# Windowed cross-attention layer with layer norms and a quantised feed-forward block

A Trainium2 kernel in raw Bass, and a series of changes to it. Each change is traced through the code, then its result is given.

The first phase steps through 16 batches. PE forms projections, scores and weighted sums, ACT does exponentials and leading parts, DVE does row maxima, rotations and layer-norm moments, Pool does remainders and bias, and SP issues the loads, staging copies and stores. The residual stream `x_res` is stored to `x1_scratch`, and four increments of `a_done` separate this phase from the next, whose buffers reuse the same SBUF bytes. The second phase runs 8 tiles of 512 tokens through a rounded first matrix and Gelu, keeps two hidden tiles on chip and spills six. The third phase rounds the hidden values, multiplies by the second matrix and adds bias and residual. Explicit semaphore counts, mostly derived from the batch or tile index, order all engines.

## The inputs

The reference program's inputs, by name, type and shape:

~~~text
x: float32 [16, 256, 512]
ctx_1024: float32 [16, 256, 512]
L0_xattn_wq: float32 [512, 512]
L0_xattn_wk: float32 [512, 512]
L0_xattn_wv: float32 [512, 512]
L0_xattn_wo_w: float32 [512, 512]
L0_xattn_wo_b: float32 [512]
L0_ffn_W_in: float32 [512, 2048]
L0_ffn_b_in: float32 [2048]
L0_ffn_W_out: float32 [2048, 512]
L0_ffn_b_out: float32 [512]
~~~

## The kernel

This version passes the check below. Parts that the changes do not touch are left out, as marked.

~~~python
from contextlib import ExitStack
import numpy as np
import concourse.bass as bass
from concourse import mybir
ACT = mybir.ActivationFunctionType
ALU = mybir.AluOpType
AX_X = mybir.AxisListType.X
F32 = mybir.dt.float32
F32R = mybir.dt.float32r
BF16 = mybir.dt.bfloat16
F16 = mybir.dt.float16
I32 = mybir.dt.int32
ABSMAX = bass.bass_isa.ReduceOp.absmax
P = 128
NB, S, D = 16, 256, 512
H, DK = 16, 32
FF = 2048
TOK = NB * S
KC = D // P
NC4 = H // KC
WINDOW = 128
STACK = P // DK
MROW = 3 * DK
VW = DK + 1
GW = NC4 * VW
FC = FF // P
TT = 512
NT = TOK // TT
SUB = TT // P
KEPT = 2
SPILT = NT - KEPT
EPS = 1e-5
SCORE_SCALE = float(np.sqrt(DK))
CONSTS = 3
TABLES = 5
QMIN = 1e-8
MAGIC = 1.5 * 2.0 ** 23
NEG = float(np.finfo(np.float32).min)
RSQRT_SEED = float(0x5F3759DF)
LN_ST = 7
LN_SC = 14
# ... lines 42 to 55 left out
def build(nc, t):
# ... lines 57 to 59 left out
    x1_d = nc.dram_tensor("x1_scratch", [TOK, D], F32, kind="Internal").ap()
# ... lines 61 to 63 left out
    hid_d = nc.dram_tensor("hidden_scratch", [SPILT * FC, P, TT], F32, kind="Internal").ap()
    win_rows = t["winT"].rearrange("(j p) d -> j p d", p=P)
    wout_rows = t["wout"].rearrange("(j p) d -> j p d", p=P)
    with ExitStack() as ctx:
        def sem(name):
            return ctx.enter_context(nc.semaphore(name))
        def sb(name, shape, dt=F32, where=ctx):
            return where.enter_context(nc.sbuf_tensor(name, shape, dt))
# ... lines 72 to 113 left out
        bn = sb("bn", [P, 2, 2, 6], F32, pa)
        mv = sb("mv", [P, 2, 2, 2], F32, pa)
        veps = sb("veps", [P, 2], F32, pa)
        rstd = sb("rstd", [P, 2], F32, pa)
        nt_t = sb("nt_t", [P, 2], F32, pa)
        nmr = sb("nmr", [P, 2], F32, pa)
        veps2 = sb("veps2", [P, 2 * NB], F32, pa)
        nt_t2 = sb("nt_t2", [P, 2 * NB], F32, pa)
        dmax = sb("dmax", [P, 2 * NB], F32, pa)
        w_s = sb("w_s", [P, 4], F32, pa)
        pa.close()
        pb = ExitStack()
        wout_int = sb("wout_int", [P, FC, D], BF16, pb)
        h_kept = sb("h_kept", [P, KEPT * FC, TT], F32, pb)
        xq = sb("xq", [P, 2, SUB, D], F32, pb)
        qT_hi = sb("qT_hi", [P, 2, KC, TT], BF16, pb)
        qT_lo = sb("qT_lo", [P, 2, KC, TT], BF16, pb)
        h_ring = sb("h_ring", [P, 4, TT], F32, pb)
        wo_raw = sb("wo_raw", [P, 2, D], F32, pb)
        b_out = sb("b_out", [P, D], F32, pb)
        hmax = sb("hmax", [P, NT * FC], F32, pb)
        x_a = sb("x_a", [P, 2 * NB], F32, pb)
        x_b = sb("x_b", [P, 2 * NB], F32, pb)
        g_scale = sb("g_scale", [P, FC], F32, pb)
        wout_amax = sb("wout_amax", [P, FC], F32, pb)
        wout_pow = sb("wout_pow", [P, FC], F32, pb)
        wout_man = sb("wout_man", [P, FC], F32, pb)
        wp_s = sb("wp_s", [P, 2, 4], F32, pb)
        h_int = sb("h_int", [P, 4, TT], F32, pb)
        g_hi = sb("g_hi", [P, 4, TT], F16, pb)
        g_lo = sb("g_lo", [P, 4, TT], F16, pb)
        o_out = sb("o_out", [P, 2, D], F32, pb)
        pb.close()
        bank = [ctx.enter_context(nc.psum_tensor(f"bank{i}", [P, 512], F32)) for i in range(8)]
# ... lines 148 to 177 left out
        bset, bset_pool = sem("bset"), sem("bset_pool")
        z_done, z_round, qt_mm, qt_hi, qt_lo = (sem(n) for n in ("z_done", "z_round", "qt_mm", "qt_hi", "qt_lo"))
        h_mm, gelu_done, hmax_done = sem("h_mm"), sem("gelu_done"), sem("hmax_done")
        h_out = [sem(f"h_out{i}") for i in range(4)]
        wo_chain = sem("wo_chain")
        cset, cset_pool = sem("cset"), sem("cset_pool")
        h_in = [sem(f"h_in{i}") for i in range(4)]
        xc_in = [sem(f"xc_in{i}") for i in range(2)]
        xc_b = sem("xc_b")
        hint_done, g_done, ghi_done, glo_done, y_mm, y_done = (
            sem(n) for n in ("hint_done", "g_done", "ghi_done", "glo_done", "y_mm", "y_done"))
        y_out = [sem(f"y_out{i}") for i in range(2)]
        ROPE_OPS = 6
        WQ_OPS = 7
        WO_OPS = 8
        LN2_OPS = 5
        STAGED = 16 * (STACK - 1)
        SLOT = {"k": 0, "q": 1}
        ORDER = [NC4 * c + i for i in range(NC4) for c in range(KC)]
        def steps(e, step):
            step(0, 0, False, False, True, True)
            step(1, 1, False, True, True, True)
            with e.Fori(1, NB // 2 - 1) as i:
                step(2 * i, 0, True, True, True, True)
                step(2 * i + 1, 1, True, True, True, True)
            step(NB - 2, 0, True, True, True, False)
            step(NB - 1, 1, True, True, False, False)
        def wait(e, s, value):
            if isinstance(value, int) and value <= 0:
                return
            e.wait_ge(s, value)
        def chain(e, s, base, separate=False):
            n = [0]
            def link(ins):
# ... lines 212 to 218 left out
        def rsqrt_seed(dve, link, v, r):
            link(dve.tensor_scalar(r.bitcast(I32), v.bitcast(I32), 1, None, ALU.logical_shift_right))
            link(dve.tensor_scalar(r.bitcast(I32), r.bitcast(I32), -1.0, RSQRT_SEED, ALU.mult, ALU.add))
# ... lines 222 to 227 left out
        def apart(e):
            e.sem_inc(passed, 1)
# ... lines 230 to 236 left out
        def _(sp):
            def load_ctx(j):
                wait(sp, c_lo, 2 * j)
                sp.dma_start(ctx_raw[:], ctx_cols[:, :, bass.ds(j * S, S)]).then_inc(ctx_in, 16)
            def load_xln(j):
                wait(sp, xt_mm, 2 * j)
                sp.dma_start(x_ln[:], x_rows[bass.ds(j, 1)].rearrange("o p s d -> p (o s) d")).then_inc(xln_in, 16)
            def load_xres(j):
                wait(sp, x1_out, 16 * j)
                apart(sp)
                wait(sp, y2_done, 2 * j)
                sp.dma_start(x_res[:], x_rows[bass.ds(j, 1)].rearrange("o p s d -> p (o s) d")).then_inc(xres_in, 16)
            def store_x1(j):
                sp.wait_ge(res_done, 2 * j + 2)
                sp.dma_start(x1_rows[bass.ds(j, 1)].rearrange("o p s d -> p (o s) d"), x_res[:]).then_inc(x1_out, 16)
            def load_win(j):
                wait(sp, wq_chain, WQ_OPS * j)
                sp.dma_start(w_raw[:], win_rows[bass.ds(j, 1)].rearrange("o p d -> p (o d)")).then_inc(win_in, 16)
            def stage_group(n, j, i):
                rows = slice(DK * i, DK * (i + 1))
                if i == 0:
                    sp.wait_ge(lo_done[n], 2 * (j + 1))
                    apart(sp)
                wait(sp, stacked[n], NC4 * j + i)
                for r, part in enumerate({"k": (part_hi, part_lo, part_hi), "q": (part_hi, part_hi, part_lo)}[n]):
                    sp.dma_start(stage[DK * r:DK * (r + 1), SLOT[n]], part[n][rows].bitcast(F32)).then_inc(stage_in[n], 16)
            wsrc = {n: t[n].rearrange("(c p) e -> p c e", p=P) for n in ("wk", "wq", "wv", "wo")}
            load_xln(0)
            sp.dma_start(ident[:], t["c_ident"]).then_inc(ident_in, 16)
            load_ctx(0)
            for n in ("wk", "wq", "wv"):
                sp.dma_start(weight_stage[n], wsrc[n]).then_inc(w_in[n], 16)
            sp.dma_start(rope[:].rearrange("p a b s -> p a (b s)"), t["c_rope"]).then_inc(c_in, 16)
            sp.dma_start(mask[:], t["c_mask"]).then_inc(c_in, 16)
            sp.dma_start(sel[:], t["c_sel"]).then_inc(c_in, 16)
            sp.dma_start(wo_b[:], t["wo_b"]).then_inc(c_in, 16)
            sp.dma_start(b_in[:], t["b_in"]).then_inc(c_in, 16)
            load_xln(1)
            load_ctx(1)
# ... lines 276 to 285 left out
            stage_group("k", 0, 3)
            def step(b, has_o, has_proj, has_xt, has_next):
                stage_group("q", b, 2)
                if has_o:
                    load_xres(b - 1)
                stage_group("q", b, 3)
                if has_xt:
                    load_xln(b + 2)
                if has_proj:
                    stage_group("k", b + 1, 0)
                    stage_group("k", b + 1, 1)
                    stage_group("q", b + 1, 0)
                    stage_group("k", b + 1, 2)
                if has_next:
                    load_ctx(b + 3)
                if has_proj:
                    stage_group("q", b + 1, 1)
                    stage_group("k", b + 1, 3)
                    load_win(b + 1)
                if has_o:
                    store_x1(b - 1)
            step(0, False, True, True, True)
            step(1, True, True, True, True)
            with sp.Fori(1, NB // 2 - 2) as i:
                step(2 * i, True, True, True, True)
                step(2 * i + 1, True, True, True, True)
            for b in range(NB - 4, NB):
                step(b, True, b + 1 < NB, b + 2 < NB, b + 3 < NB)
            load_xres(NB - 1)
            store_x1(NB - 1)
            sp.wait_ge(x1_out, 16 * NB)
            sp.wait_ge(a_done, 4)
            sp.dma_start(b_out[:], t["b_out"]).then_inc(b_out_in, 16)
            def load_xq(n, par):
                wait(sp, qt_mm, n - 1)
                sp.dma_start(xq[:, par], x1_tiles[bass.ds(n, 1)].rearrange("o p u d -> p (o u) d")).then_inc(b_in_sem[par], 16)
            def load_wout(j, par):
                wait(sp, wo_chain, WO_OPS * (j - 1))
                sp.dma_start(wo_raw[:, par], wout_rows[bass.ds(j, 1)].rearrange("o p d -> p (o d)")).then_inc(wo_raw_in[par], 16)
            def store_hidden(n):
                for f in range(FC):
                    sp.wait_ge(gelu_done, FC * n + f + 1)
                    sp.dma_start(hid_d[bass.ds(FC * n + f, 1)].rearrange("o p t -> p (o t)"), h_ring[:, f % 4]).then_inc(h_out[f % 4], 16)
            def tile_b(n, par, spilt, more):
                load_wout(2 * n, 0)
                load_wout(2 * n + 1, 1)
                if spilt:
                    store_hidden(n)
                if more:
                    load_xq(n + 2, par)
            load_xq(0, 0)
            load_xq(1, 1)
            tile_b(0, 0, True, True)
            tile_b(1, 1, True, True)
            with sp.Fori(1, SPILT // 2) as i:
                tile_b(2 * i, 0, True, True)
                tile_b(2 * i + 1, 1, True, True)
            for n in range(SPILT, NT):
                tile_b(n, n % 2, False, n + 2 < NT)
            def load_xc(i, par, tile):
                wait(sp, qt_mm, NT)
                wait(sp, y_done, SUB * (i - 1))
                sp.dma_start(xq[:, par], x1_tiles[bass.ds(tile, 1)].rearrange("o p u d -> p (o u) d")).then_inc(xc_in[par], 16)
            def store_y(i, tile):
                for u in range(SUB):
                    sp.wait_ge(y_done, SUB * i + u + 1)
                    sp.dma_start(out_tiles[bass.ds(tile, 1), :, u].rearrange("o p d -> p (o d)"), o_out[:, u % 2]).then_inc(y_out[u % 2], 16)
            load_xc(0, 0, SPILT)
            load_xc(1, 1, SPILT + 1)
# ... lines 355 to 361 left out
            for q in y_out:
                sp.wait_ge(q, 16 * NT * SUB // 2)
        @block.tensor
        def _(pe):
# ... lines 366 to 393 left out
            def qk_tile(j, which, half):
# ... lines 395 to 405 left out
                for a in range(2):
                    e = slice((2 * half + a) * P, (2 * half + a + 1) * P)
                    for c in range(KC):
                        mm = split3(dst[:, a * S:(a + 1) * S], (w_hi[w][:, c, e], w_lo[w][:, c, e]),
                                    (src[0][:, c], src[1][:, c]), c == 0, c == KC - 1)
                mm.then_inc(qk_mm[which], 1)
            def o_products(j, has_proj):
                for s in range(2):
# ... lines 414 to 498 left out
            LAG = 2
            def step(b, par, has_c, has_o, has_proj, has_xt):
                tiles = [[] for _ in range(H // 2)]
                if has_proj:
                    tiles[0] += [lambda: qk_tile(b + 1, "k", 0)]
                    tiles[1] += [lambda: qk_tile(b + 1, "k", 1)]
                    tiles[2] += [lambda: x_transposes(b + 1, 0), lambda: x_transposes(b + 1, 1)]
                if has_o:
                    tiles[2] += [lambda: o_transposes(b - 1, 0), lambda: o_transposes(b - 1, 1)]
                if has_proj:
                    tiles[3] += [lambda: qk_tile(b + 1, "q", 0)]
                    tiles[4] += [lambda: qk_tile(b + 1, "q", 1)]
                    tiles[5] += [lambda: v_tile(b + 1, 0)]
                    tiles[6] += [lambda: v_tile(b + 1, 1, range(2))]
                    tiles[7] += [lambda: v_tile(b + 1, 1, range(2, KC))]
                for n in range(H):
                    scores(b, n)
                    if n % 2:
                        for tile in tiles[n // 2]:
                            tile()
                heavy = o_products(b - 1, has_proj) if has_o else iter(())
                for _ in range(4):
                    next(heavy, None)
                max_transposes(b)
                for _ in range(2):
                    next(heavy, None)
                for n in range(H + LAG):
                    if n < H:
                        scores_t(b, n)
                    next(heavy, None)
                    if n >= LAG:
                        weighted(b, par, n - LAG)
                assert next(heavy, "none") == "none"
                w_transposes(b, has_proj)
# ... lines 533 to 540 left out
            def q_transposes(n, par):
                for u in range(SUB):
                    pe.wait_ge(z_round, SUB * n + u + 1)
                    if u == 0:
                        wait(pe, qt_lo, KC * n)
                        wait(pe, qt_hi, KC * n)
                    for c in range(KC):
                        mm = pe.transpose(bank[4 + c][:, u * P:(u + 1) * P], xq[:, par, u, c * P:(c + 1) * P], ident[:])
                mm.then_inc(qt_mm, 1)
            def hidden_chunk(n, par, f):
                if f == 0:
# ... lines 552 to 558 left out
                mm.then_inc(h_mm, 1)
            def tile_b(n, par, more):
                for f in range(FC):
                    hidden_chunk(n, par, f)
                    if f == 9 and more:
                        q_transposes(n + 1, 1 - par)
# ... lines 565 to 572 left out
            pe.wait_ge(wo_chain, WO_OPS * FC)
            pe.wait_ge(gelu_done, FC * NT)
            def tile_c(i, par):
                wait(pe, y_done, SUB * (i - 1))
                for f in range(FC):
                    pe.wait_ge(ghi_done, FC * i + f + 1)
                    pe.wait_ge(glo_done, FC * i + f + 1)
                    for u in range(SUB):
                        for part in (g_hi, g_lo):
                            mm = pe.matmul(bank[4 * par + u][:], part[:, f % 4, u * P:(u + 1) * P], wout_int[:, f],
                                           start=f == 0 and part is g_hi, stop=f == FC - 1 and part is g_lo)
                    mm.then_inc(y_mm, 1)
# ... lines 585 to 590 left out
        def _(act):
            def split_hi(which, j):
                act.wait_ge(rope_step[which], ROPE_OPS * (j + 1))
                wait(act, stage_in[which], STAGED * NC4 * j)
                act.copy(part_hi[which][:], roped[:]).then_inc(hi_done[which], 1)
            def ctx_hi(j):
                act.wait_ge(ctx_in, 16 * (j + 1))
                wait(act, v_mm, 2 * j)
                act.copy(cT_hi[:], ctx_raw[:]).then_inc(c_hi, 1)
            def norm1(j):
                act.wait_ge(ln1_chain, LN_SC * (j + 1))
                for s in range(2):
                    act.activation(x_ln[:, s], x_ln[:, s], ACT.Identity, bias=nmr[:, s:s + 1],
                                   scale=rstd[:, s:s + 1]).then_inc(ln1_norm, 1)
            def lead(src, s, done):
                act.copy(t_hi[:, :, s * P:(s + 1) * P], src[s][:].rearrange("p (c t) -> p c t", c=KC)).then_inc(done, 1)
            def xt_lead(j, s):
                act.wait_ge(xt_mm, 2 * j + s + 1)
                lead(q_bank, s, xt_hi)
            def ot_lead(j, s, has_q):
                act.wait_ge(ot_mm, 2 * j + s + 1)
                if s == 0 and has_q:
                    act.wait_ge(qk_mm["q"], 2 * (j + 3))
                lead(pv_bank, s, ot_hi)
            def v_copy(j, par, s):
                act.wait_ge(v_mm, 2 * j + s + 1)
                act.copy(v_sb[:, par, s, :, 0:DK], kv_bank[s][:].rearrange("p (h d) -> p h d", h=H)).then_inc(v_done, 1)
            def centre(j, s):
                if s == 0:
                    act.wait_ge(ln2_chain, LN2_OPS * (j + 1) - 1)
                    wait(act, dmax_done, 2 * j)
                act.activation(rt[:, s].rearrange("p c t -> p (c t)"), x_res[:, s], ACT.Identity, bias=mv[:, 1, s, 0:1], scale=-1.0).then_inc(y2_done, 1)
            def max_copy(b, i):
                act.wait_ge(mT_mm, b + 1)
                act.copy(q_st[MROW:P, i::NC4, :],
                         pv_bank[1][MROW:P, 0:S].rearrange("p (o t) -> p o t", o=1).to_broadcast([P - MROW, KC, S])).then_inc(mT_done, 1)
            def stack_q(j, i):
                act.wait_ge(stage_in["q"], STAGED * (NC4 * j + i + 1))
                wait(act, st_mm, H * (j - 1) + KC * (i + 1))
                act.copy(q_st[0:MROW, i::NC4, :], stage[0:MROW, SLOT["q"]]).then_inc(stacked["q"], 1)
            def softmax_exp(b, n):
                act.wait_ge(st_mm, H * b + n + 1)
                wait(act, pv_mm, H * b + n - 3)
                act.activation(probs[:, n % 4].rearrange("p k q -> p (k q)"), ring[n % 2][:], ACT.Exp,
                               scale=SCORE_SCALE).then_inc(exp_done, 1)
            act.wait_ge(xln_in, 16)
            norm1(0)
# ... lines 638 to 640 left out
            def weight_hi(n):
                act.wait_ge(w_in[n], 16)
                act.copy(w_hi[n][:], weight_stage[n]).then_inc(w_hi_done, 1)
            for n in ("wk", "wq", "wv"):
                weight_hi(n)
            split_hi("k", 0)
            split_hi("q", 0)
            weight_hi("wo")
            v_copy(0, 0, 0)
            v_copy(0, 0, 1)
            ctx_hi(1)
            stack_q(0, 0)
            stack_q(0, 1)
            def step(b, par, has_c, has_o, has_proj, has_xt):
                stack_q(b, 2)
                if has_c:
                    centre(b - 2, 0)
                    centre(b - 2, 1)
                if has_proj:
                    norm1(b + 1)
                if has_proj:
                    xt_lead(b + 1, 0)
                    xt_lead(b + 1, 1)
                stack_q(b, 3)
                if has_proj:
                    split_hi("k", b + 1)
                if has_o:
                    ot_lead(b - 1, 0, has_proj)
                    ot_lead(b - 1, 1, has_proj)
                if has_proj:
                    v_copy(b + 1, 1 - par, 0)
                    v_copy(b + 1, 1 - par, 1)
                max_copy(b, 0)
                for n in range(H):
                    softmax_exp(b, n)
                    if n in (1, 3, 5):
                        max_copy(b, (n + 1) // 2)
                    if n == 4 and has_proj:
                        split_hi("q", b + 1)
                    if n == 8 and has_xt:
                        ctx_hi(b + 2)
                    if n == 13 and has_proj:
                        stack_q(b + 1, 0)
                act.wait_ge(wt_mm, b + 1)
                act.copy(win_int[:, :, bass.ds(b * P, P)],
                         q_bank[0][:].bitcast(BF16)[:, 0:D].rearrange("p (c f) -> p c f", c=KC)).then_inc(wt_done, 1)
                if has_proj:
                    stack_q(b + 1, 1)
# ... lines 689 to 699 left out
            def scale_tile(n, par):
                act.wait_ge(b_in_sem[par], 8 * n + (16 if par == 0 else 8))
                for u in range(SUB):
                    col = bass.ds(SUB * n + u, 1)
                    act.activation(xq[:, par, u], xq[:, par, u], ACT.Identity, bias=x_b[:, col],
                                   scale=x_a[:, col]).then_inc(z_done, 1)
            def lead(n, par):
                act.wait_ge(qt_mm, n + 1)
                for c in range(KC):
                    act.copy(qT_hi[:, par, c], bank[4 + c][:]).then_inc(qt_hi, 1)
            def tile_b(n, par, spilt, more):
                for f in range(FC):
                    act.wait_ge(h_mm, FC * n + f + 1)
                    if spilt:
                        if f < 4:
                            wait(act, h_out[f], 64 * n)
                            wait(act, hmax_done, FC * n + f - 3)
                        else:
                            act.wait_ge(h_out[f % 4], 64 * n + 16 * (f // 4))
                            act.wait_ge(hmax_done, FC * n + f - 3)
                        dst = h_ring[:, f % 4]
                    else:
                        dst = h_kept[:, (n - SPILT) * FC + f]
                    act.activation(dst, bank[f % 4][:], ACT.Gelu, bias=b_in[:, f:f + 1],
                                   scale=g_scale[:, f:f + 1]).then_inc(gelu_done, 1)
                    if f == 4 and more:
                        scale_tile(n + 1, 1 - par)
                    if f == 11 and more:
                        lead(n + 1, 1 - par)
# ... lines 729 to 737 left out
            act.wait_ge(cset, 4)
            def load_hidden(n, f):
                act.dma_start(h_ring[:, f % 4], hid_d[bass.ds(FC * n + f, 1)].rearrange("o p t -> p (o t)")).then_inc(h_in[f % 4], 16)
            for q in h_out:
                act.wait_ge(q, 16 * SPILT * FC // 4)
            for f in range(4):
                load_hidden(0, f)
            def lead_c(i, f):
                act.wait_ge(g_done, FC * i + f + 1)
                if f >= 4:
                    act.wait_ge(y_mm, FC * i + f - 3)
                else:
                    wait(act, y_mm, FC * i + f - 3)
                act.copy(g_hi[:, f % 4], h_int[:, f % 4]).then_inc(ghi_done, 1)
            def tile_c(i, src, spilt, more):
                for f in range(FC + 1):
                    if f < FC:
                        if spilt:
                            act.wait_ge(h_in[f % 4], 64 * src + 16 * (f // 4) + 16)
                        wait(act, glo_done, FC * i + f - 3)
                        wait(act, ghi_done, FC * i + f - 3)
                        chunk = h_ring[:, f % 4] if spilt else h_kept[:, FC * src + f]
                        act.activation(h_int[:, f % 4], chunk, ACT.Identity, bias=magic_c[:], scale=tiny[:, 5:6]).then_inc(hint_done, 1)
                    if f >= 1:
                        lead_c(i, f - 1)
                        if spilt and (more or f - 1 + 4 < FC):
                            act.wait_ge(hint_done, FC * i + f)
                            n, g = (src, f + 3) if f + 3 < FC else (src + 1, f + 3 - FC)
                            load_hidden(n, g)
            for i in range(KEPT):
                tile_c(i, i, False, True)
            with act.Fori(0, SPILT - 1) as i:
                tile_c(KEPT + i, i, True, True)
            tile_c(NT - 1, SPILT - 1, True, False)
        @block.vector
        def _(dve):
            def moments(link, src, which):
                for s in range(2):
                    link(dve.bn_stats(bn[:, which, s], src[:, s]))
                for s in range(2):
                    apart(dve)
                    link(dve.bn_aggr(mv[:, which, s], bn[:, which, s]))
            def ln1_moments(j):
                dve.wait_ge(xln_in, 16 * (j + 1))
                wait(dve, ln1_chain, LN_SC * j)
                link = chain(dve, ln1_moment, LN_ST * j)
# ... lines 784 to 788 left out
                assert link.count[0] == LN_ST
            def ln2_moments(j):
                dve.wait_ge(res_done, 2 * (j + 1))
                wait(dve, y2_done, 2 * j)
                link = chain(dve, ln2_chain, LN2_OPS * j)
                moments(link, x_res, 1)
                link(dve.tensor_copy(ln2_mv[:, bass.ds(2 * j, 2)], mv[:, 1]))
                assert link.count[0] == LN2_OPS
            def largest(j, s):
                dve.wait_ge(y2_done, 2 * j + s + 1)
                dve.tensor_reduce(dmax[:, bass.ds(2 * j + s, 1)], rt[:, s].rearrange("p c t -> p (c t)"), AX_X, ALU.max,
                                  apply_absolute_value=True).then_inc(dmax_done, 1)
            def residual(j, s):
                dve.wait_ge(o_mm, 2 * j + s + 1)
                if s == 0:
                    dve.wait_ge(xres_b, 2 * (j + 1))
                dve.tensor_tensor(x_res[:, s], kv_bank[s][:], x_res[:, s], ALU.add).then_inc(res_done, 1)
            def row_maxima(b, n):
                h = ORDER[n]
                dve.wait_ge(s_mm, H * b + n + 1)
                apart(dve)
                for qb in range(2):
                    sc = ring[n % 2][:, qb * S:(qb + 1) * S]
                    dve.tensor_tensor_reduce(sc, sc, mask[:, qb], 1.0, NEG, ALU.add, ALU.max,
                                             row_max[:, qb, h:h + 1]).then_inc(max_done, 1)
            def split_max(b):
                dve.wait_ge(max_done, 2 * H * (b + 1))
                dve.tensor_scalar(neg_max[:, :, MROW:MROW + H].bitcast(F32R), row_max[:], -1.0, None, ALU.mult).then_inc(msplit, 1)
                dve.wait_ge(msplit, 2 * b + 1)
                dve.scalar_tensor_tensor(out=neg_max[:, :, MROW + H:P].bitcast(F32R), in0=row_max[:], scalar=-1.0,
                                         in1=neg_max[:, :, MROW:MROW + H], op0=ALU.mult, op1=ALU.subtract).then_inc(msplit, 1)
            def stack_k(j, i):
                dve.wait_ge(stage_in["k"], STAGED * (NC4 * j + i + 1))
                wait(dve, st_mm, H * (j - 1) + KC * (i + 1))
                dve.tensor_copy(k_st[0:MROW, i::NC4, :], stage[0:MROW, SLOT["k"]]).then_inc(stacked["k"], 1)
            def rotate(j, which, half):
                base = ROPE_OPS * j + 3 * half
                a, b = (z[:].rearrange("p (c s) -> p c s", c=2) for z in (q_bank if which == "q" else kv_bank))
                cos, sin = rope[:, 0], rope[:, 1]
                s = rope_step[which]
                if half == 0:
                    dve.wait_ge(qk_mm[which], 2 * (j + 1))
                    if which == "k":
                        wait(dve, lo_done["q"], 2 * j)
                        wait(dve, dmax_done, 2 * (j - 2))
                    else:
                        dve.wait_ge(lo_done["k"], 2 * (j + 1))
                dve.tensor_tensor(rt[:, 0], a, (cos, sin)[half], ALU.mult).then_inc(s, 1)
                dve.tensor_tensor(rt[:, 1], b, (sin, cos)[half], ALU.mult).then_inc(s, 1)
                dve.wait_ge(s, base + 2)
                dve.tensor_tensor(roped[:, 2 * half:2 * half + 2], rt[:, 0], rt[:, 1],
                                  (ALU.subtract, ALU.add)[half]).then_inc(s, 1)
                dve.wait_ge(s, base + 3)
            def rest(src, s, lead, count, done):
                dve.wait_ge(lead, count)
                tok = slice(s * P, (s + 1) * P)
                dve.tensor_tensor(t_lo[:, :, tok], src[s][:].rearrange("p (c t) -> p c t", c=KC),
                                  t_hi[:, :, tok].bitcast(F32), ALU.subtract).then_inc(done, 1)
            def xt_rest(j, s):
                rest(q_bank, s, xt_hi, 2 * j + s + 1, xt_lo)
            def ot_rest(j, s):
                rest(pv_bank, s, ot_hi, 2 * j + s + 1, ot_lo)
            def normalise(b, i):
                src = pv_bank[i % 2][:, 0:2 * GW].rearrange("p (q c e) -> p q c e", q=2, c=KC)
                dve.wait_ge(pv_mm, H * b + KC * (i + 1))
                wait(dve, onorm, NC4 * b + i)
                dve.reciprocal(o_rec[:], src[:, :, :, DK:VW]).then_inc(rec_done, 1)
                dve.wait_ge(rec_done, NC4 * b + i + 1)
                dve.tensor_tensor(o_n[:, :, :, i], src[:, :, :, 0:DK], o_rec[:].to_broadcast([P, 2, KC, DK]), ALU.mult).then_inc(onorm, 1)
            def quantise_win(b):
                dve.wait_ge(win_in, 16 * (b + 1))
# ... lines 860 to 870 left out
            dve.memset(neg_max[:], 0.0).then_inc(const_done, 1)
            dve.memset(magic_c[:], MAGIC).then_inc(const_done, 1)
            dve.wait_ge(ident_in, 16)
            dve.tensor_copy(ident_b[:], ident[:]).then_inc(const_done, 1)
            dve.wait_ge(const_done, CONSTS)
            def weight_lo(i, n):
                dve.wait_ge(w_hi_done, i + 1)
                dve.tensor_tensor(w_lo[n][:], weight_stage[n], w_hi[n][:].bitcast(F32), ALU.subtract).then_inc(w_lo_done, 1)
# ... lines 879 to 883 left out
            dve.memset(v_sb[:, :, :, :, DK:VW], 1.0).then_inc(ones_done, 1)
            dve.wait_ge(c_in, 16 * TABLES)
            for which in ("k", "q"):
                rotate(0, which, 0)
                rotate(0, which, 1)
            weight_lo(3, "wo")
            ln1_moments(1)
            for i in range(NC4):
                stack_k(0, i)
            def step(b, par, has_c, has_o, has_proj, has_xt):
                between = {p: [] for p in range(H // 2)}
                if has_c:
                    between[0] += [lambda: largest(b - 2, 0), lambda: largest(b - 2, 1)]
                if has_proj:
                    between[2] += [lambda: xt_rest(b + 1, 0), lambda: xt_rest(b + 1, 1)]
                    between[3] += [lambda: rotate(b + 1, "k", 0)]
                    between[4] += [lambda: rotate(b + 1, "k", 1)]
                if has_o:
                    between[6] += [lambda: ot_rest(b - 1, 0), lambda: ot_rest(b - 1, 1)]
                for n in range(H):
                    row_maxima(b, n)
                    if n % 2:
                        for work in between[n // 2]:
                            work()
                split_max(b)
                if has_proj:
                    rotate(b + 1, "q", 0)
                    rotate(b + 1, "q", 1)
                    stack_k(b + 1, 0)
                quantise_win(b)
                normalise(b, 0)
                if has_xt:
                    ln1_moments(b + 2)
                if has_proj:
                    stack_k(b + 1, 1)
                if has_o:
                    residual(b - 1, 0)
                normalise(b, 1)
                if has_proj:
                    stack_k(b + 1, 2)
                normalise(b, 2)
                if has_o:
                    residual(b - 1, 1)
                    ln2_moments(b - 1)
                normalise(b, 3)
                if has_proj:
                    stack_k(b + 1, 3)
            steps(dve, step)
            largest(NB - 2, 0)
            largest(NB - 2, 1)
            ot_rest(NB - 1, 0)
            ot_rest(NB - 1, 1)
            residual(NB - 1, 0)
            residual(NB - 1, 1)
            ln2_moments(NB - 1)
            link = chain(dve, ln2_end, 0)
            link(dve.tensor_scalar(veps2[:], ln2_mv[:, :, 1], EPS, None, ALU.add))
            rsqrt_seed(dve, link, veps2[:], ln2_r[:])
            rsqrt(dve, link, veps2[:], ln2_r[:], nt_t2[:])
            link(dve.scalar_tensor_tensor(out=ln2_b[:], in0=ln2_mv[:, :, 0], scalar=-1.0,
                                          in1=ln2_r[:], op0=ALU.mult, op1=ALU.mult))
            largest(NB - 1, 0)
            largest(NB - 1, 1)
            dve.wait_ge(dmax_done, 2 * NB)
            link(dve.tensor_tensor(ymax[:], dmax[:], ln2_r[:], ALU.mult))
            dve.drain().then_inc(a_done, 1)
            dve.wait_ge(a_done, 4)
            dve.tensor_reduce(tiny[:, 0:1], ymax[:], AX_X, ALU.max).then_inc(bset, 1)
            dve.wait_ge(bset_pool, 1)
            link = chain(dve, bset, 1)
# ... lines 954 to 958 left out
            link(dve.tensor_scalar(tiny[:, 6:7], tiny[:, 2:3], 1.0 / 32767.0, 1.0 / 127.0, ALU.mult, ALU.mult))
            dve.tensor_scalar(g_scale[:], win_amax[:], tiny[:, 6:7], None, ALU.mult).then_inc(bset, 1)
            def round_tile(n, par):
                for u in range(SUB):
                    dve.wait_ge(z_done, SUB * n + u + 1)
                    dve.tensor_scalar(xq[:, par, u], xq[:, par, u], MAGIC, MAGIC, ALU.add, ALU.subtract).then_inc(z_round, 1)
            def rest(n, par):
                for c in range(KC):
                    dve.wait_ge(qt_hi, KC * n + c + 1)
                    dve.tensor_tensor(qT_lo[:, par, c], bank[4 + c][:], qT_hi[:, par, c], ALU.subtract).then_inc(qt_lo, 1)
            def quantise_wout(j, par):
                link = chain(dve, wo_chain, WO_OPS * j)
                col = bass.ds(j, 1)
                s = wp_s[:, par]
                dve.wait_ge(wo_raw_in[par], 8 * j + (16 if par == 0 else 8))
                link(dve.tensor_reduce(s[:, 0:1], wo_raw[:, par], AX_X, ALU.max, apply_absolute_value=True))
                link(dve.tensor_scalar(s[:, 1:2], s[:, 0:1], QMIN, None, ALU.max))
# ... lines 976 to 982 left out
                assert link.count[0] == WO_OPS
            def tile_b(n, par, spilt, more):
                for f in range(FC):
                    dve.wait_ge(gelu_done, FC * n + f + 1)
                    src = h_ring[:, f % 4] if spilt else h_kept[:, (n - SPILT) * FC + f]
                    dve.tensor_reduce(hmax[:, bass.ds(FC * n + f, 1)], src, AX_X, ALU.max,
                                      apply_absolute_value=True).then_inc(hmax_done, 1)
                    if f == 5 and more:
                        round_tile(n + 1, 1 - par)
                    if f == 7:
                        quantise_wout(2 * n, 0)
                    if f == 11 and more:
                        rest(n + 1, 1 - par)
                    if f == 14:
                        quantise_wout(2 * n + 1, 1)
# ... lines 998 to 1004 left out
            for n in range(SPILT, NT):
                tile_b(n, n % 2, False, n + 1 < NT)
            dve.wait_ge(hmax_done, FC * NT)
            dve.tensor_reduce(tiny[:, 0:1], hmax[:], AX_X, ALU.max).then_inc(cset, 1)
            dve.wait_ge(cset_pool, 1)
            link = chain(dve, cset, 1)
# ... lines 1011 to 1016 left out
            link(dve.tensor_scalar(wout_man[:], wout_man[:], 0.5, None, ALU.mult))
            def integers(i, f):
                dve.wait_ge(hint_done, FC * i + f + 1)
                dve.tensor_scalar(h_int[:, f % 4], h_int[:, f % 4], MAGIC, wout_man[:, f:f + 1],
                                  ALU.subtract, ALU.mult).then_inc(g_done, 1)
            def result(i, par):
                dve.wait_ge(y_mm, FC * (i + 1))
                dve.wait_ge(xc_b, SUB * (i + 1))
                for u in range(SUB):
                    if u < 2:
                        wait(dve, y_out[u], 32 * i)
                    else:
                        dve.wait_ge(y_out[u % 2], 32 * i + 16)
                    dve.scalar_tensor_tensor(out=o_out[:, u % 2], in0=bank[4 * par + u][:], scalar=tiny[:, 6:7],
                                             in1=xq[:, par, u], op0=ALU.mult, op1=ALU.add).then_inc(y_done, 1)
            def tile_c(i, par, has_last):
                for f in range(FC):
                    integers(i, f)
                    dve.wait_ge(ghi_done, FC * i + f + 1)
                    dve.tensor_tensor(g_lo[:, f % 4], h_int[:, f % 4], g_hi[:, f % 4], ALU.subtract).then_inc(glo_done, 1)
                    if f == 4 and has_last:
                        result(i - 1, 1 - par)
            tile_c(0, 0, False)
            tile_c(1, 1, True)
            with dve.Fori(1, NT // 2) as i:
                tile_c(2 * i, 0, True)
                tile_c(2 * i + 1, 1, True)
            result(NT - 1, 1)
        @block.gpsimd
        def _(pool):
            def split_lo(which, j, half):
                c = slice(2 * half, 2 * half + 2)
                if half == 0:
                    pool.wait_ge(hi_done[which], j + 1)
                pool.tensor_tensor(part_lo[which][:, c], roped[:, c], part_hi[which][:, c].bitcast(F32), ALU.subtract).then_inc(lo_done[which], 1)
            def ctx_lo(j, half):
                c = slice(2 * half, 2 * half + 2)
                if half == 0:
                    pool.wait_ge(c_hi, j + 1)
                pool.tensor_tensor(cT_lo[:, c], ctx_raw[:, c], cT_hi[:, c].bitcast(F32), ALU.subtract).then_inc(c_lo, 1)
            def bias_x(j):
                pool.wait_ge(xres_in, 16 * (j + 1))
                for s in range(2):
                    pool.tensor_tensor(x_res[:, s], x_res[:, s], wo_b[:], ALU.add).then_inc(xres_b, 1)
# ... lines 1061 to 1088 left out
            def step(b, par, has_c, has_o, has_proj, has_xt):
                if has_proj:
                    ln1_scale(b + 1)
                if has_o:
                    bias_x(b - 1)
                if has_proj:
                    split_lo("k", b + 1, 0)
                    split_lo("k", b + 1, 1)
                for n in range(H):
                    band(b, n)
                    if n in (5, 6) and has_proj:
                        split_lo("q", b + 1, n - 5)
                    if n in (9, 11) and has_xt:
                        ctx_lo(b + 2, (n - 9) // 2)
# ... lines 1103 to 1106 left out
            pool.wait_ge(bset, 1)
            pool.partition_all_reduce(tiny[:, 1:2], tiny[:, 0:1], P, ABSMAX).then_inc(bset_pool, 1)
            pool.wait_ge(cset, 1)
            pool.partition_all_reduce(tiny[:, 1:2], tiny[:, 0:1], P, ABSMAX).then_inc(cset_pool, 1)
            pool.wait_ge(b_out_in, 16)
            def bias_tile(i, par):
                pool.wait_ge(xc_in[par], 8 * i + (16 if par == 0 else 8))
                for u in range(SUB):
                    pool.tensor_tensor(xq[:, par, u], xq[:, par, u], b_out[:], ALU.add).then_inc(xc_b, 1)
            with pool.Fori(0, NT // 2) as i:
                bias_tile(2 * i, 0)
                bias_tile(2 * i + 1, 1)
_WEIGHTS = {"wq": "L0_xattn_wq", "wk": "L0_xattn_wk", "wv": "L0_xattn_wv", "wo": "L0_xattn_wo_w"}
def kernel(**inputs):
# ... lines 1121 to 1126 left out
    arrays["wo_b"] = np.tile(a["L0_xattn_wo_b"], (P, 1))
# ... lines 1128 to 1130 left out
    arrays["b_out"] = np.tile(a["L0_ffn_b_out"], (P, 1))
# ... lines 1132 to 1134 left out
    t = {n: nc.dram_tensor("in_" + n, v.shape, mybir.dt.from_np(v.dtype), kind="ExternalInput").ap()
         for n, v in arrays.items()}
    t["out"] = nc.dram_tensor("out_0", (TOK, D), F32, kind="ExternalOutput").ap()
# ... lines 1138 to 1141 left out
~~~

## The check

Each version is built for the chip and then run in the instruction-level simulator with its race detector on. The run must end, and the outputs must be finite and agree with the reference within bounds. A version can fail by a data race (a PSUM bank conflict among them), a semaphore race, a deadlock, NaN or inf, wrong values, a read of memory that it has not written, or a refusal by the build. The simulator fills memory that was never written with NaN and refuses most reads of bytes that still belong to an earlier tile.

## Change 1, to the kernel above

~~~diff
--- before.py
+++ after.py
@@ -123,9 +123,9 @@
         w_s = sb("w_s", [P, 4], F32, pa)
         pa.close()
         pb = ExitStack()
+        xq = sb("xq", [P, 2, SUB, D], F32, pb)
         wout_int = sb("wout_int", [P, FC, D], BF16, pb)
         h_kept = sb("h_kept", [P, KEPT * FC, TT], F32, pb)
-        xq = sb("xq", [P, 2, SUB, D], F32, pb)
         qT_hi = sb("qT_hi", [P, 2, KC, TT], BF16, pb)
         qT_lo = sb("qT_lo", [P, 2, KC, TT], BF16, pb)
         h_ring = sb("h_ring", [P, 4, TT], F32, pb)
@@ -333,8 +333,6 @@
                     store_hidden(n)
                 if more:
                     load_xq(n + 2, par)
-            load_xq(0, 0)
-            load_xq(1, 1)
             tile_b(0, 0, True, True)
             tile_b(1, 1, True, True)
             with sp.Fori(1, SPILT // 2) as i:
~~~

The change declares `xq` first in the second-phase group of buffers and removes the calls `load_xq(0, 0)` and `load_xq(1, 1)` that precede the first `tile_b` on the sync queue. Two things are to be checked: whether the bytes `xq` now shares with first-phase buffers are free at its first write, and whether `b_in_sem` reaches each count that `scale_tile` waits for, with the matching tile in `xq`.

`xq` takes 2 * 4 * 512 * 4 bytes, 16 KiB per partition, at the front of the reused region. With the two calls gone, SP first writes it in `load_xq(n + 2, par)` inside `tile_b`. That stands behind `sp.wait_ge(a_done, 4)`, to which the DVE adds 1 by a `drain` after its last first-phase op. The new position is covered by the phase boundary.

`scale_tile(0, 0)` waits for `b_in_sem[0]` at 8 * 0 + 16 = 16. Each `load_xq` adds 16, and the first is now `load_xq(2, 0)`, issued after `store_hidden(0)`, which begins with `gelu_done` at 1.

The Gelu of chunk 0 needs `h_mm` at 1, a product of tile 0's transposed data. `q_transposes` for tile 0 waits for `z_round` at 1, `round_tile` for `z_done` at 1, and only `scale_tile` raises `z_done`. So SP has 0 of 1, PE 0 of 1, DVE 0 of 1 and ACT 0 of 16, and ACT's sixteen lie behind SP's own wait. The circle is closed. That load would also bring tile 2 in tile 0's place, but it is never issued.

Verdict: it deadlocks.

Result: the version deadlocked.

~~~text
DeadlockException: Deadlock detected!
simulate(): machine quiescent with 62 timeline(s) still parked — deadlock:
  core 0 I-11009: parked on SemWait { wait: SyncWait { sync_type: semaphore, id: 184, ant_name: Some("cset"), wait_mode: sem_ge_imm, wait_value: Some(1), wait_reg: None }, receive_overhead_ns: 35 }
  core 0 I-11012: parked on DeviceAcquire { device: Engine { engine: Pool, component: WAIT_STAGE }, role: OTHER, parts: DeviceParts { mask: 65535, mode: 0 } }
  core 0 I-11297: parked on DeviceAcquire { device: Engine { engine: Activation, component: WAIT_STAGE }, role: OTHER, parts: DeviceParts { mask: 65535, mode: 0 } }
  core 0 I-3529: parked on DeviceAcquire { device: Engine { engine: PE, component: WAIT_STAGE }, role: OTHER, parts: DeviceParts { mask: 65535, mode: 0 } }
[cut]
~~~

## Change 2, to the kernel above

~~~diff
--- before.py
+++ after.py
@@ -123,9 +123,9 @@
         w_s = sb("w_s", [P, 4], F32, pa)
         pa.close()
         pb = ExitStack()
+        xq = sb("xq", [P, 2, SUB, D], F32, pb)
         wout_int = sb("wout_int", [P, FC, D], BF16, pb)
         h_kept = sb("h_kept", [P, KEPT * FC, TT], F32, pb)
-        xq = sb("xq", [P, 2, SUB, D], F32, pb)
         qT_hi = sb("qT_hi", [P, 2, KC, TT], BF16, pb)
         qT_lo = sb("qT_lo", [P, 2, KC, TT], BF16, pb)
         h_ring = sb("h_ring", [P, 4, TT], F32, pb)
@@ -190,6 +190,7 @@
         ROPE_OPS = 6
         WQ_OPS = 7
         WO_OPS = 8
+        AHEAD = 2
         LN2_OPS = 5
         STAGED = 16 * (STACK - 1)
         SLOT = {"k": 0, "q": 1}
@@ -260,6 +261,9 @@
                 wait(sp, stacked[n], NC4 * j + i)
                 for r, part in enumerate({"k": (part_hi, part_lo, part_hi), "q": (part_hi, part_hi, part_lo)}[n]):
                     sp.dma_start(stage[DK * r:DK * (r + 1), SLOT[n]], part[n][rows].bitcast(F32)).then_inc(stage_in[n], 16)
+            def load_xq(n, par):
+                wait(sp, qt_mm, n - 1)
+                sp.dma_start(xq[:, par], x1_tiles[bass.ds(n, 1)].rearrange("o p u d -> p (o u) d")).then_inc(b_in_sem[par], 16)
             wsrc = {n: t[n].rearrange("(c p) e -> p c e", p=P) for n in ("wk", "wq", "wv", "wo")}
             load_xln(0)
             sp.dma_start(ident[:], t["c_ident"]).then_inc(ident_in, 16)
@@ -310,15 +314,16 @@
                 step(2 * i, True, True, True, True)
                 step(2 * i + 1, True, True, True, True)
             for b in range(NB - 4, NB):
+                if b == NB - 1:
+                    sp.wait_ge(qk_mm["k"], 2 * NB)
+                    load_xq(0, 0)
+                    load_xq(1, 1)
                 step(b, True, b + 1 < NB, b + 2 < NB, b + 3 < NB)
             load_xres(NB - 1)
             store_x1(NB - 1)
             sp.wait_ge(x1_out, 16 * NB)
             sp.wait_ge(a_done, 4)
             sp.dma_start(b_out[:], t["b_out"]).then_inc(b_out_in, 16)
-            def load_xq(n, par):
-                wait(sp, qt_mm, n - 1)
-                sp.dma_start(xq[:, par], x1_tiles[bass.ds(n, 1)].rearrange("o p u d -> p (o u) d")).then_inc(b_in_sem[par], 16)
             def load_wout(j, par):
                 wait(sp, wo_chain, WO_OPS * (j - 1))
                 sp.dma_start(wo_raw[:, par], wout_rows[bass.ds(j, 1)].rearrange("o p d -> p (o d)")).then_inc(wo_raw_in[par], 16)
@@ -333,8 +338,6 @@
                     store_hidden(n)
                 if more:
                     load_xq(n + 2, par)
-            load_xq(0, 0)
-            load_xq(1, 1)
             tile_b(0, 0, True, True)
             tile_b(1, 1, True, True)
             with sp.Fori(1, SPILT // 2) as i:
@@ -652,12 +655,12 @@
             stack_q(0, 0)
             stack_q(0, 1)
             def step(b, par, has_c, has_o, has_proj, has_xt):
-                stack_q(b, 2)
+                if has_proj:
+                    norm1(b + 1)
                 if has_c:
                     centre(b - 2, 0)
                     centre(b - 2, 1)
-                if has_proj:
-                    norm1(b + 1)
+                stack_q(b, 2)
                 if has_proj:
                     xt_lead(b + 1, 0)
                     xt_lead(b + 1, 1)
@@ -899,7 +902,7 @@
                     between[3] += [lambda: rotate(b + 1, "k", 0)]
                     between[4] += [lambda: rotate(b + 1, "k", 1)]
                 if has_o:
-                    between[6] += [lambda: ot_rest(b - 1, 0), lambda: ot_rest(b - 1, 1)]
+                    between[5] += [lambda: ot_rest(b - 1, 0), lambda: ot_rest(b - 1, 1)]
                 for n in range(H):
                     row_maxima(b, n)
                     if n % 2:
@@ -924,11 +927,11 @@
                 normalise(b, 2)
                 if has_o:
                     residual(b - 1, 1)
-                    ln2_moments(b - 1)
                 normalise(b, 3)
                 if has_proj:
                     stack_k(b + 1, 3)
             steps(dve, step)
+            ln2_moments(NB - 2)
             largest(NB - 2, 0)
             largest(NB - 2, 1)
             ot_rest(NB - 1, 0)
@@ -1029,18 +1032,24 @@
                         dve.wait_ge(y_out[u % 2], 32 * i + 16)
                     dve.scalar_tensor_tensor(out=o_out[:, u % 2], in0=bank[4 * par + u][:], scalar=tiny[:, 6:7],
                                              in1=xq[:, par, u], op0=ALU.mult, op1=ALU.add).then_inc(y_done, 1)
-            def tile_c(i, par, has_last):
+            def tile_c(i, par, has_last, has_next):
                 for f in range(FC):
-                    integers(i, f)
+                    if f + 1 < FC:
+                        integers(i, f + 1)
+                    elif has_next:
+                        integers(i + 1, 0)
                     dve.wait_ge(ghi_done, FC * i + f + 1)
                     dve.tensor_tensor(g_lo[:, f % 4], h_int[:, f % 4], g_hi[:, f % 4], ALU.subtract).then_inc(glo_done, 1)
                     if f == 4 and has_last:
                         result(i - 1, 1 - par)
-            tile_c(0, 0, False)
-            tile_c(1, 1, True)
-            with dve.Fori(1, NT // 2) as i:
-                tile_c(2 * i, 0, True)
-                tile_c(2 * i + 1, 1, True)
+            integers(0, 0)
+            tile_c(0, 0, False, True)
+            tile_c(1, 1, True, True)
+            with dve.Fori(1, NT // 2 - 1) as i:
+                tile_c(2 * i, 0, True, True)
+                tile_c(2 * i + 1, 1, True, True)
+            tile_c(NT - 2, 0, True, True)
+            tile_c(NT - 1, 1, True, False)
             result(NT - 1, 1)
         @block.gpsimd
         def _(pool):
~~~

The change moves `xq` and its first two loads earlier, reorders work in the ACT and DVE steps, takes `ln2_moments(b - 1)` out of the step and adds `ln2_moments(NB - 2)` after it, and runs `integers` one chunk ahead. Two things are to be checked: whether the early `load_xq` writes only bytes no longer in use, and whether `ln2_chain` reaches the count each `centre` awaits.

The early `load_xq(0, 0)` and `load_xq(1, 1)` stand before SP's `step` for b = 15, behind `sp.wait_ge(qk_mm["k"], 2 * NB)`, a count of 32. SP gets there only through its steps 2 to 14. In step 2 its `load_xres(1)` waits for `y2_done` at 2, and only `centre` raises `y2_done`. Whether the early write happens at all therefore rests on the second place.

`steps` first passes `has_c` as true for b = 2. ACT then runs `norm1(3)` and `centre(0, 0)`, which waits for `ln2_chain` at LN2_OPS * 1 - 1 = 4. The DVE's remaining calls are `ln2_moments(NB - 2)` and `ln2_moments(NB - 1)`, both after `steps(dve, step)`, so the count is 0.

In step 2 the DVE issues `row_maxima(2, 0)` and `row_maxima(2, 1)`, then `between[0]`: `largest(0, 0)` waits for `y2_done` at 1. ACT has 0 of 4 and the links lie behind the DVE's wait; the DVE has 0 of 1 and the increment lies behind ACT's wait. SP joins with 0 of 2. All stop in step 2.

Verdict: it deadlocks.

Result: the version deadlocked.

~~~text
DeadlockException: Deadlock detected!
simulate(): machine quiescent with 13 timeline(s) still parked — deadlock:
  Core 0: DVE waits for ACT, ACT waits for DVE.
  The program has branches, so an instruction said to be still to come may never run.
  Core 0: DVE is stuck at I-11274 (FusedRegOps, just before kernel.py:802): y2_done (Sem121) is 0 and must be >= 1. ACT I-5599 (Activation, kernel.py:625) would add 1, but comes 1 instruction after I-11222, where ACT is stuck; 11 more instructions would add to it.
  Core 0: ACT is stuck at I-11222 (FusedRegOps, just before kernel.py:625): ln2_chain (Sem120) is 0 and must be >= 4. DVE I-8691 (BNStats, kernel.py:779) would add 1, but comes 625 instructions after I-11274, where DVE is stuck; 9 more instructions would add to it.
  Core 0: PE is stuck at I-2006 (Matmult,
~~~

## Change 3, to the kernel above

~~~diff
--- before.py
+++ after.py
@@ -652,12 +652,12 @@
             stack_q(0, 0)
             stack_q(0, 1)
             def step(b, par, has_c, has_o, has_proj, has_xt):
+                if has_proj:
+                    norm1(b + 1)
                 stack_q(b, 2)
                 if has_c:
                     centre(b - 2, 0)
                     centre(b - 2, 1)
-                if has_proj:
-                    norm1(b + 1)
                 if has_proj:
                     xt_lead(b + 1, 0)
                     xt_lead(b + 1, 1)
@@ -893,13 +893,14 @@
             def step(b, par, has_c, has_o, has_proj, has_xt):
                 between = {p: [] for p in range(H // 2)}
                 if has_c:
-                    between[0] += [lambda: largest(b - 2, 0), lambda: largest(b - 2, 1)]
+                    between[0] += [lambda: ln2_moments(b - 2)]
+                    between[3] += [lambda: largest(b - 2, 0), lambda: largest(b - 2, 1)]
                 if has_proj:
                     between[2] += [lambda: xt_rest(b + 1, 0), lambda: xt_rest(b + 1, 1)]
                     between[3] += [lambda: rotate(b + 1, "k", 0)]
                     between[4] += [lambda: rotate(b + 1, "k", 1)]
                 if has_o:
-                    between[6] += [lambda: ot_rest(b - 1, 0), lambda: ot_rest(b - 1, 1)]
+                    between[5] += [lambda: ot_rest(b - 1, 0), lambda: ot_rest(b - 1, 1)]
                 for n in range(H):
                     row_maxima(b, n)
                     if n % 2:
@@ -924,11 +925,11 @@
                 normalise(b, 2)
                 if has_o:
                     residual(b - 1, 1)
-                    ln2_moments(b - 1)
                 normalise(b, 3)
                 if has_proj:
                     stack_k(b + 1, 3)
             steps(dve, step)
+            ln2_moments(NB - 2)
             largest(NB - 2, 0)
             largest(NB - 2, 1)
             ot_rest(NB - 1, 0)
~~~

The change moves `norm1` to the front of the ACT step, moves `ln2_moments` into the next DVE step, and shifts `largest` to a later slot and `ot_rest` to an earlier one. Two things are to be checked: whether `rt` is held for `centre` and `largest` between the `rotate` calls around them, and whether `ln2_moments` runs once per batch, on `x_res` of that batch, without a circular wait.

`rotate` and `centre` write `rt`; `largest` reads it. `rotate(b, "q", 1)`, in DVE step b - 1, ends with `dve.wait_ge(s, base + 3)`. Only afterwards does the DVE issue `ln2_moments(b - 2)`, and `centre(b - 2, 0)` waits for its fourth link, 5(b - 1) - 1. On the other side, `between[3]` lists `largest` before `rotate(b + 1, "k", 0)`, which waits for `dmax_done` at 2(b - 1): both halves. `rt` is held.

`has_c` covers j = 0 to 13, and the calls after `steps` cover 14 and 15: sixteen calls, bases 0 to 75. `res_done` at 2(j + 1) puts batch j in `x_res`, and `load_xres(j + 1)` waits for both `centre(j, s)`.

`ln2_moments(b - 2)` needs `residual(b - 2, s)` and `centre(b - 3, s)`, both issued in step b - 1. `xt_rest` and `largest` follow `between[0]`. `ot_rest` in `between[5]` needs `ot_lead`, which stands behind the "k" rotations of `between[3]` and `between[4]` and `qk_mm["q"]` at 2(b + 2), from PE's `tiles[4]`, issued before `scores(b, 10)`. Each of these waits points backwards.

Verdict: it passes the check.

Result: the version passed the check.
